# A change to a kernel

A Trainium2 kernel in raw Bass for eight cores. Each change is traced through the code before it is run; then its result is given, and at the end why.

## The inputs

From the reference program:

~~~python
kernel_name = 'mk_recurrent_d1_jaxref_4096_6a0637'
def setup_inputs(seed: int = 0):
    np.random.seed(seed)
    _w = jnp.asarray
    def _L0_attn_setup():
        import math
        import jax, jax.numpy as jnp
        import numpy as np
        B, T, E = (2, 2048, 4096)
        H, HKV = (32, 8)
        DH = E // H
        G = H // HKV
        ROPE_THETA = 500000.0
        ROPE_FACTOR = 32.0
        HI_FREQ_FACTOR = 4.0
        LO_FREQ_FACTOR = 1.0
        ORIG_CTX = 8192
        def _rope_cos_sin(t_len):
            inv_freq = 1.0 / ROPE_THETA ** (jnp.arange(0, DH, 2, dtype=jnp.float32) / DH)
            wavelen = 2.0 * math.pi / inv_freq
            cut_lo = ORIG_CTX / HI_FREQ_FACTOR
            cut_hi = ORIG_CTX / LO_FREQ_FACTOR
            inv_freq = jnp.where(wavelen > cut_hi, inv_freq / ROPE_FACTOR, inv_freq)
            smooth = (ORIG_CTX / wavelen - LO_FREQ_FACTOR) / (HI_FREQ_FACTOR - LO_FREQ_FACTOR)
            smoothed = (1.0 - smooth) * inv_freq / ROPE_FACTOR + smooth * inv_freq
            is_medium = ~(wavelen < cut_hi) & ~(wavelen > cut_lo)
            inv_freq = jnp.where(is_medium, smoothed, inv_freq)
            pos = jnp.arange(t_len, dtype=jnp.float32)
            freqs = pos[:, None] * inv_freq[None, :]
            emb = jnp.concatenate([freqs, freqs], axis=-1)
            return (jnp.cos(emb), jnp.sin(emb))
        def _rotate_half(x):
            x1, x2 = jnp.split(x, 2, axis=-1)
            return jnp.concatenate([-x2, x1], axis=-1)
        key = jax.random.key(seed)
        kx, kq, kk, kv, ko = jax.random.split(key, 5)
        w = lambda k, shape: jax.random.normal(k, shape, jnp.float32) * 0.02
        return {'x': jax.random.normal(kx, (B, T, E), jnp.float32), 'Wq': w(kq, (E, E)), 'Wk': w(kk, (HKV * DH, E)), 'Wv': w(kv, (HKV * DH, E)), 'Wo': w(ko, (E, E))}
    _L0_attn_in = _L0_attn_setup()
    def _L0_ffn_setup():
        import jax, jax.numpy as jnp
        import numpy as np
        ALPHA = 32
        R = 16
        SCALING = ALPHA / R
        key = jax.random.key(seed)
        k1, k2, k3, k4 = jax.random.split(key, 4)
        B_, S, D = (4, 2048, 4096)
        H, r, O = (8, R, 4096)
        x = jax.random.normal(k1, (B_, S, D), dtype=jnp.float32)
        A = jax.random.normal(k2, (H, r, D), dtype=jnp.float32) * 0.02
        Bm = jax.random.normal(k3, (H, O, r), dtype=jnp.float32) * 0.02
        Wr = jax.random.normal(k4, (H, D), dtype=jnp.float32) * 0.02
        br = jnp.zeros((H,), dtype=jnp.float32)
        return {'x': x, 'A': A, 'B': Bm, 'Wr': Wr, 'br': br}
    _L0_ffn_in = _L0_ffn_setup()
    _d = {
        "L0_attn_x": _L0_attn_in["x"],
        "L0_attn_Wq": _L0_attn_in["Wq"],
        "L0_attn_Wk": _L0_attn_in["Wk"],
        "L0_attn_Wv": _L0_attn_in["Wv"],
        "L0_attn_Wo": _L0_attn_in["Wo"],
        "L0_ffn_A": _L0_ffn_in["A"],
        "L0_ffn_B": _L0_ffn_in["B"],
        "L0_ffn_Wr": _L0_ffn_in["Wr"],
        "L0_ffn_br": _L0_ffn_in["br"],
    }
    _x0 = _d["L0_attn_x"]
    _d["L0_attn_x"] = jax.random.normal(jax.random.fold_in(jax.random.key(seed), 1), (8, 2048, 4096), dtype=_x0.dtype)
    del _x0
    return _d
~~~

## The kernel

This version passes the check below. Parts that the changes do not touch are left out, as marked.

~~~python
import math
import numpy as np
from contextlib import ExitStack
import concourse.bass as bass
import concourse.mybir as mybir
from concourse.bass_utils import run_bass_kernel_spmd
F32 = mybir.dt.float32
BF16 = mybir.dt.bfloat16
AF = mybir.ActivationFunctionType
ALU = mybir.AluOpType
AX = mybir.AxisListType
CSHIFT = 12.0
ISQ = 1.0 / math.sqrt(128.0)
LN_EPS = 1e-5
T, E, HKV, GQ = 2048, 4096, 8, 4
NEC = E // 128
TBL = T // 128
TCH = T // 512
# ... lines 19 to 26 stand in the diff
U_V0, U_K0, U_Q0, U_V1 = 0, TBL, TBL + TCH, TBL + 2 * TCH
U_Q1 = 2 * TBL + 2 * TCH
N_DENSE = 1
UNITS += [("q", 1, tc) for tc in range(TCH)]
HEAD_UNITS = {0: list(range(U_Q1 + N_DENSE, U_Q1 + TCH))}
for _hg in range(1, NS):
# ... lines 33 to 39 left out
NU = len(UNITS)
VST, ROPED, _r, _v = {}, {}, 0, [0, 0]
for _u, (_k, _, _) in enumerate(UNITS):
# ... lines 43 to 47 left out
SLICES = [("k", 0), ("q", 0), ("a", 0), ("q", 1)]
for _hg in range(2, NS):
# ... lines 50 to 53 left out
SIDX = {s: i for i, s in enumerate(SLICES)}
UEND = {}
for _u, (_k, _n, _) in enumerate(UNITS):
    if _k != "v":
        UEND[(_k, _n)] = _u + 1
def sl_pieces(s):
    return [(s[0], s[1], q) for q in range(5 if s[0] == "a" else 4)]
PIECES = sl_pieces(("k", 0)) + sl_pieces(("q", 0))
PIECES += [("cos", 0, 0), ("cos", 0, 1), ("sin", 0, 0), ("sin", 0, 1)]
PIECES += [("v", 1, q) for q in range(16)]
PIECES += sl_pieces(("a", 0)) + sl_pieces(("q", 1))
N_A = len(PIECES)
# ... lines 66 to 84 stand in the diff
PIDX = {p: i for i, p in enumerate(PIECES)}
# ... lines 86 to 92 stand in the diff
    _cnt[_s] += 1
    P_SEQ.append(_cnt[_s])
    P_PREV.append(_last[_s])
    _last[_s] = _p
TILES = []
for _hg in range(NS):
    TILES += [(_hg, "A", 0, 0), (_hg, "B", 0, 0)]
# ... lines 100 to 107 stand in the diff
_pr = _mk = 0
for _n, (_hg, _kd, _tq, _f) in enumerate(TILES):
    PR.append(_pr)
# ... lines 111 to 118 left out
H_FIRST = {}
for _n, (_hg, _kd, _tq, _f) in enumerate(TILES):
    if _kd == "A" and _tq == 0:
        H_FIRST[_hg] = _n
H_FIRST[NS] = NT
def place(n):
    hg = max(h for h in range(NS) if H_FIRST[h] <= n)
    return hg, n - H_FIRST[hg]
PLACE = [place(n) for n in range(NT)]
EXPR = {"A": (128, 1024), "B": (256, 640), "F": (0, 1024)}
def parts(kd, tq, f):
    if kd == "A":
        return [(4 * tq, 512, 512, 0), (4 * tq + 1, 128, 384, 128)]
    if kd == "B":
        return [(4 * tq + 2, 256, 256, 256), (4 * tq + 3, 512, 128, 384)]
    return [(2 * f, 0, 512, 0), (2 * f + 1, 512, 512, 0)]
FILL, U_SLOT = [], {}
for _hg in range(NS):
    _mm = [(u, c) for u in HEAD_UNITS[_hg] for c in range(NEC)]
    _n = 24 if _hg else 23
    for _i in range(_n):
        _a, _b = len(_mm) * _i // _n, len(_mm) * (_i + 1) // _n
        FILL.append(_mm[_a:_b])
        for _u, _c in _mm[_a:_b]:
            U_SLOT[_u] = len(FILL) - 1
FILL += [[]] * (NT + LAG - len(FILL))
# ... lines 145 to 156 stand in the diff
    x_tok = dtt("x_tok", [T, E], F32, kind="ExternalInput").ap()
    xT = dtt("xT", [E, T], F32, kind="ExternalInput").ap()
    wq4 = dtt("wq4", [NS, 128, E], F32, kind="ExternalInput").ap()
    wk4 = dtt("wk4", [HKV, 128, E], F32, kind="ExternalInput").ap()
    wv4 = dtt("wv4", [2, 128, 4 * E], F32, kind="ExternalInput").ap()
# ... lines 162 to 171 left out
    ctxs = dtt("ctxs", [TCH, 128, NS * 512], BF16, kind="Internal").ap()
    outT = dtt("outT", [E, T], F32, kind="ExternalOutput").ap()
    with ExitStack() as ctx:
        BASE = (nc.sbuf_base + 31) // 32 * 32
        ST = BASE + 131072
        R = ST + 8192
        CN = R + 71680
        def at(name, off, cols, dt):
            return nc.alloc_sbuf_tensor_at(name, [128, cols], dt, offset=off)
        def sem(name):
            return ctx.enter_context(nc.semaphore(name))
        big = at("big", BASE, NEC * T, BF16)
# ... lines 184 to 194 stand in the diff
        cosb = at("cosb", R + 16896, T, BF16)
        sinb = at("sinb", R + 20992, T, BF16)
        vb = [at("vb0", R + 33280, T, BF16), at("vb1", R + 37376, T, BF16)]
        pT = [at("pT%d" % i, R + 41472 + 2048 * i, 1024, BF16) for i in range(4)]
        sacc = [at("sacc0", R + 49664, 1024, F32), at("sacc1", ST + 4096, 1024, F32)]
        hi = at("hi", R + 53760, 512, BF16)
        lo = at("lo", R + 54784, 512, BF16)
        rd = at("rd", R + 55808, 512, F32)
        ev = [at("ev%d" % i, R + 57856 + 1024 * i, 512, BF16) for i in range(2)]
        t12 = at("t12", R + 68608, 512, BF16)
# ... lines 205 to 213 stand in the diff
        cm2 = at("cm2", CN + 256, 256, BF16)
        ones = at("ones", CN + 768, 128, BF16)
        brr = at("brr", CN + 1024, 8, F32)
        sml = at("sml", CN + 1056, 16, F32)
        bst = [at("bst%d" % i, CN + 1120 + 192 * i, 48, F32) for i in range(2)]
# ... lines 219 to 222 left out
        C_EPS, C_SH, C_MV, C_LN, C_RS, C_NM = 0, 1, 2, 6, 8, 10
        S = [ctx.enter_context(nc.psum_tensor("S%d" % i, [128, 1024], F32)) for i in range(2)]
        P = [ctx.enter_context(nc.psum_tensor("P%d" % i, [128, 512], F32)) for i in range(2)]
        C = [ctx.enter_context(nc.psum_tensor("C%d" % i, [128, 512], F32)) for i in range(2)]
# ... lines 227 to 232 stand in the diff
        ln_d, rs_d, nm_d = sem("ln_d"), sem("rs_d"), sem("nm_d")
        nv, na = sem("nv"), sem("na")
        tr_mm, tr_ev = sem("tr_mm"), sem("tr_ev")
        wv_ld = [sem("wv_ld%d" % i) for i in range(8)]
        wv_c = sem("wv_c")
        w_ld = [sem("w_ld%d" % i) for i in range(4)]
        w_cast = sem("w_cast")
        pj_mm, pj_ev = sem("pj_mm"), sem("pj_ev")
        v_st = [sem("v_st0"), sem("v_st1")]
        v_ld = [sem("v_ld0"), sem("v_ld1")]
        rope_m, rope_d = sem("rope_m"), sem("rope_d")
        aw_mm = sem("aw_mm")
        rt_lg, rt_mx, rt_ex = sem("rt_lg"), sem("rt_mx"), sem("rt_ex")
        rt_rc, rt_sc, lb_d = sem("rt_rc"), sem("rt_sc"), sem("lb_d")
        lt_mm, lt_ev = sem("lt_mm"), sem("lt_ev")
        lw_st, lw_ld = sem("lw_st"), sem("lw_ld")
        sc_mm, act_d, mk_d = sem("sc_mm"), sem("act_d"), sem("mk_d")
        pv_mm = sem("pv_mm")
        sum_d, cb_d, h_d, hl_d = sem("sum_d"), sem("cb_d"), sem("h_d"), sem("hl_d")
        rd_d, cx_d = sem("rd_d"), sem("cx_d")
        ct_st = [sem("ct_st0"), sem("ct_st1")]
        b_ld = [sem("b_ld%d" % i) for i in range(TCH)]
        b2_ld = [sem("b2_ld%d" % i) for i in range(TCH)]
        g_mm, g_act = sem("g_mm"), sem("g_act")
        o_mm, o_mul, o_add = sem("o_mm"), sem("o_mul"), sem("o_add")
        xr_ld = [sem("xr_ld%d" % i) for i in range(4)]
        o_st = [sem("o_st%d" % i) for i in range(4)]
        def bigb(tb, c):
            o = (tb // 4) * NEC * 512 + c * 512 + (tb % 4) * 128
            return big[:, o:o + 128]
        def bigc(tc, c):
            o = tc * NEC * 512 + c * 512
            return big[:, o:o + 512]
# ... lines 266 to 279 left out
        def pdst(p):
            kind, n, q = PIECES[p]
            cs = slice(q * 1024, q * 1024 + pwidth(kind, q))
# ... lines 283 to 289 stand in the diff
                return sinb[:, cs]
            return wb[SIDX[(kind, n)] % 2][:, cs]
        blk = ctx.enter_context(nc.Block("main"))
        @blk.sync
        def _(sp):
            def load_x(xq):
                tb, qq = xq // 4, xq % 4
                if xq >= NXS:
                    otb, oqq = (xq - NXS) // 4, (xq - NXS) % 4
                    if oqq < 3:
# ... lines 300 to 305 stand in the diff
            def load_piece(p):
                s = p_slot(p)
                w = pwidth(PIECES[p][0], PIECES[p][2])
                if P_PREV[p] is not None:
                    sp.wait_ge(w_cast, P_PREV[p] + 1)
                sp.dma_start(out=st[s][:, 0:w], in_=psrc(p)).then_inc(w_ld[s], 16)
# ... lines 312 to 328 stand in the diff
            sp.wait_ge(v_st[1], 16 * VST[U_V0 + 15])
            sp.dma_start(out=vb[0][:, :], in_=vscr[0, :, :]).then_inc(v_ld[0], 16)
# ... lines 331 to 336 stand in the diff
                    ck = 4 * hg + tq
# ... lines 338 to 349 stand in the diff
                    if h >= 2:
                        sp.wait_ge(pv_mm, PR[H_FIRST[GQ * (h - 1)]])
                    if h == 4:
# ... lines 353 to 375 stand in the diff
                    sp.wait_ge(o_add, u - 3)
                sp.dma_start(out=xr[u % 4][:, :], in_=xT[eb * 128:(eb + 1) * 128, tc * 512:(tc + 1) * 512]
                             ).then_inc(xr_ld[u % 4], 16)
            def store_out(u):
                eb, tc = OUNITS[u]
# ... lines 381 to 390 stand in the diff
                if u:
# ... lines 392 to 399 stand in the diff
            for s in range(4):
                sp.wait_ge(o_st[s], 16 * (NO // 4))
        @blk.tensor
        def _(pe):
            def transposes(tb, qq):
                k = 4 * tb + qq
                if qq < 3:
                    pe.wait_ge(nv, 3 * tb + qq + 1)
                else:
                    pe.wait_ge(na, tb + 1)
                if k >= 2:
                    pe.wait_ge(tr_ev, k - 1)
                for cc in range(8):
# ... lines 413 to 425 stand in the diff
                                   start=(c == 0), stop=(c == NEC - 1))
                if qq == 3:
                    mm.then_inc(pj_mm)
            def qk_mm(u, c):
                kind, n, tc = UNITS[u]
                i = SIDX[(kind, n)]
                if c == 0:
                    pe.wait_ge(pj_ev, u - 1)
                if tc == 0 and c % 8 == 0:
                    pe.wait_ge(w_cast, PIDX[(kind, n, c // 8)] + 1)
                mm = pe.matmul(P[u % 2][:, :], wb[i % 2][:, c * 128:(c + 1) * 128], bigc(tc, c),
                               start=(c == 0), stop=(c == NEC - 1))
# ... lines 438 to 453 stand in the diff
            for tb in range(TBL):
                for qq in range(4):
                    v_part(U_V1 + tb, qq)
            def low_t(tb):
                pe.wait_ge(lb_d, tb + 1)
# ... lines 459 to 461 left out
            for tb in range(TBL):
                if tb >= 4:
                    pe.wait_ge(lb_d, tb - 3)
                for c in range(NEC):
                    if tb == 0:
                        pe.wait_ge(w_cast, PIDX[("a", 0, (c * AWN + AWN - 1) // 1024)] + 1)
                    mm = pe.matmul(sbank(tb % 4)[:, 0:AWN], bigb(tb, c), wb[0][:, c * AWN:(c + 1) * AWN],
                                   start=(c == 0), stop=(c == NEC - 1))
                mm.then_inc(aw_mm)
                if tb >= 3:
                    low_t(tb - 3)
            for u in range(U_Q1, U_Q1 + N_DENSE):
                for c in range(NEC):
# ... lines 475 to 505 stand in the diff
                    h, ck = hg // GQ, 4 * hg + tq
                    if kd == "A":
                        if ck >= 2:
                            pe.wait_ge(cx_d, ck - 1)
                        else:
                            pe.wait_ge(lt_ev, TBL)
                        if tq == 0 and hg % GQ == 0:
                            pe.wait_ge(v_ld[h % 2], 16 * (h // 2 + 1))
                    pe.wait_ge(act_d, m + 1)
                    if kd in "AB":
                        pe.wait_ge(mk_d, MK[m])
# ... lines 517 to 564 stand in the diff
                        if k2 == "a":
                            v.wait_ge(aw_mm, TBL)
                        elif k2 == "o":
                            v.wait_ge(o_mm, O_END[n2])
                        else:
                            v.wait_ge(pj_mm, UEND[(k2, n2)])
                if kind == "cos" and q == 0:
                    v.wait_ge(tr_mm, 4 * TBL)
                if kind == "v" and q == 0:
                    v.wait_ge(pj_mm, U_V0 + TBL)
                v.wait_ge(w_ld[s], 16 * P_SEQ[p])
                w = pwidth(kind, q)
                v.tensor_copy(pdst(p), st[s][:, 0:w]).then_inc(w_cast)
            def rope(u):
                kind, n, tc = UNITS[u]
                dst = (kb if kind == "k" else qb)[n % 2]
                src = ev[u % 2]
                cs = slice(tc * 512, (tc + 1) * 512)
                v.wait_ge(pj_ev, u + 1)
                if ROPED[u] > 1:
                    v.wait_ge(rope_d, ROPED[u] - 1)
                v.tensor_tensor(t12[0:64, :], src[64:128, :], sinb[64:128, cs], ALU.mult)
                v.tensor_tensor(t12[64:128, :], src[0:64, :], sinb[0:64, cs], ALU.mult)
                v.tensor_tensor(dst[:, cs], src[:, :], cosb[:, cs], ALU.mult).then_inc(rope_m)
                v.wait_ge(rope_m, ROPED[u])
                v.tensor_tensor(dst[:, cs], dst[:, cs], t12[:, :], ALU.add).then_inc(rope_d)
            v.memset(sml[:, C_EPS:C_EPS + 1], LN_EPS)
            v.memset(sml[:, C_SH:C_SH + 1], -CSHIFT)
            v.memset(ones[:, :], 1.0)
# ... lines 594 to 611 stand in the diff
                for qq in range(3):
                    xq = 4 * tb + qq
                    if tb:
# ... lines 615 to 625 stand in the diff
            for k in range(8):
                rope(U_K0 + k)
                cast_piece(PIDX[("v", 1, 2 * k)])
# ... lines 629 to 631 left out
            for tb in range(TBL + 1):
# ... lines 633 to 638 left out
                if tb:
# ... lines 640 to 646 left out
                    v.tensor_scalar(sc8[b][:, :], ex[b][:, :], rtv[:, 4 + b:5 + b], 8.0,
                                    ALU.mult, ALU.mult).then_inc(rt_sc)
                    v.wait_ge(rt_sc, t + 1)
                    if t >= 4:
                        v.wait_ge(lt_mm, t - 3)
                    v.tensor_tensor(lowb[t % 4].rearrange("p (h r) -> p h r", r=16),
                                    sbank(t % 4)[:, 0:128].rearrange("p (h r) -> p h r", r=16),
# ... lines 654 to 660 stand in the diff
                    sa = sacc[ck % 2]
                    p = pT[PR[n] % 4]
                    if kd == "A":
                        if ck >= 2:
                            v.wait_ge(hl_d, ck - 1)
# ... lines 666 to 677 left out
                    if n in LAST_OF:
                        v.wait_ge(sum_d, PR[n] + 1)
                        v.tensor_tensor(sa[:, 0:512], sa[:, 0:512], sa[:, 512:1024], ALU.add).then_inc(cb_d)
                        v.wait_ge(cb_d, ck + 1)
                        if ck:
                            v.wait_ge(sc_mm, D_AT[ck - 1] + 1)
                            v.wait_ge(hl_d, ck)
# ... lines 685 to 713 stand in the diff
        def _(a):
            a.preload_act_table_set("natural_log_exp_and_others")
            def evac(u):
                if u >= 2:
                    if UNITS[u - 2][0] == "v":
                        a.wait_ge(v_st[u % 2], 16 * VST[u - 2])
# ... lines 720 to 726 stand in the diff
                a.dma_start(out=vscr[4 * half:4 * half + 4, :, tb * 128:(tb + 1) * 128].rearrange("h p d -> p h d"),
                            in_=ev[u % 2].rearrange("p (h d) -> p h d", d=128)).then_inc(v_st[u % 2], 16)
            def norm_scale(tb):
                b = tb % 2
                a.wait_ge(mv_d, tb + 1)
                a.activation(sml[:, C_LN + b:C_LN + b + 1], sml[:, C_MV + 2 * b + 1:C_MV + 2 * b + 2], AF.Ln,
                             bias=sml[:, C_EPS:C_EPS + 1], scale=1.0).then_inc(ln_d)
# ... lines 734 to 749 stand in the diff
                        a.wait_ge(wv_c, 8)
                    o = (tb // 4) * NEC * 512 + qq * 8 * 512
# ... lines 752 to 758 stand in the diff
            store_v(U_V0 + TBL - 1)
            for u in range(U_K0, U_V1):
                evac(u)
# ... lines 762 to 780 left out
            for n in range(NT + 1):
                if n < NT:
# ... lines 783 to 791 left out
                    else:
                        if PR[n] >= 4:
                            a.wait_ge(pv_mm, PR[n] - 3)
                            a.wait_ge(sum_d, PR[n] - 3)
                        e0, e1 = EXPR[kd]
# ... lines 797 to 821 stand in the diff
                g_.tensor_add(ob[u % 4][:, :], ob[u % 4][:, :], xr[u % 4][:, :]).then_inc(o_add)
    return nc
def _rope_tables(T):
# ... lines 825 to 851 left out
        wv4=np.ascontiguousarray(np.asarray(Wv, f).reshape(2, 512, NEC, 128).transpose(0, 3, 2, 1)
                                 .reshape(2, 128, NEC * 512)),
# ... lines 854 to 877 left out
~~~

## The check

Each version is built for the chip and then run in the instruction-level simulator with its race detector on. The run must end, and the outputs must be finite and agree with the reference within bounds. A version can fail by a data race, a semaphore race, a deadlock, NaN or inf, wrong values, a read of memory that it has not written, or a refusal by the build. The simulator fills memory that was never written with NaN and refuses most reads of bytes that still belong to an earlier tile.

## Change 1, to the kernel above

~~~diff
--- before.py
+++ after.py
@@ -19,8 +19,9 @@
 NJ = T // 128
 NS = HKV * GQ
 LAG = 2
-NXS = 6
+NXS = 8
 AWN = 136
+NVB = 6
 UNITS = [("v", 0, tb) for tb in range(TBL)]
 UNITS += [("k", 0, tc) for tc in range(TCH)] + [("q", 0, tc) for tc in range(TCH)]
 UNITS += [("v", 1, tb) for tb in range(TBL)]
@@ -66,19 +67,24 @@
 HEAD_CASTS = {}
 for _hg in range(NS):
     if _hg == NS - 1:
-        _p = [("b", 0, q) for q in range(4)] + sl_pieces(("o", 1))
-        _at = (2, 5, 8, 11, 14, 16, 18, 20)
+        _p = sl_pieces(("o", 1))
+        _at = (2, 6, 12, 18)
     elif _hg % GQ == GQ - 1:
         _i = SIDX[("q", _hg + 1)]
         _p = sl_pieces(SLICES[_i]) + sl_pieces(SLICES[_i + 1])
-        _at = (1, 3, 5, 8, 14, 16, 18, 21)
+        _at = (2, 5, 7, 10, 13, 17, 19, 22)
     else:
         _i = SIDX[("q", _hg + 1)]
         _p = sl_pieces(SLICES[_i + 1])
-        _at = (3, 8, 13, 18)
+        _at = (5, 10, 13, 19)
+        if _hg == NS - 3:
+            _p = [_p[0], ("b", 0, 0), _p[1], ("b", 0, 1), _p[2], _p[3]]
+            _at = (2, 5, 10, 13, 17, 20)
     for _a, _x in zip(_at, _p):
         HEAD_CASTS[(_hg, _a)] = len(PIECES)
         PIECES.append(_x)
+N_H = len(PIECES)
+PIECES += [("b", 0, 2), ("b", 0, 3)]
 N_B = len(PIECES)
 for _eb in range(2, NEC):
     PIECES += sl_pieces(("o", _eb))
@@ -86,7 +92,9 @@
 def p_slot(p):
     if p < N_A:
         return p % 2
-    return 0 if p < N_B else PIECES[p][2]
+    if p < N_H:
+        return 0
+    return p - N_H if p < N_B else PIECES[p][2]
 P_SEQ, P_PREV, _cnt, _last = [], [], [0, 0, 0, 0], [None] * 4
 for _p in range(len(PIECES)):
     _s = p_slot(_p)
@@ -100,8 +108,8 @@
     if _hg:
         TILES += [(_hg - 1, "D", 3, 0)]
     for _tq in range(1, 4):
-        TILES += [(_hg, "A", _tq, 0), (_hg, "B", _tq, 0), (_hg, "D", _tq - 1, 0)]
-        TILES += [(_hg, "F", _tq, f) for f in range(2 * _tq)]
+        TILES += [(_hg, "A", _tq, 0), (_hg, "B", _tq, 0), (_hg, "F", _tq, 0), (_hg, "D", _tq - 1, 0)]
+        TILES += [(_hg, "F", _tq, f) for f in range(1, 2 * _tq)]
 TILES += [(NS - 1, "D", 3, 0)]
 NT = len(TILES)
 PR, MK, LASTP, D_AT = [], [], {}, {}
@@ -145,12 +153,15 @@
 U_AT = {}
 for _u, _n in U_SLOT.items():
     U_AT[_n] = _u
-OUNITS = [(eb, tc) for tc in range(TCH) for eb in range(2)]
-OUNITS += [(eb, tc) for eb in range(2, NEC) for tc in range(TCH)]
+OUNITS = [(eb, tc) for eb in range(NEC) for tc in range(TCH)]
 NO = len(OUNITS)
-O_END = {}
-for _u, (_eb, _) in enumerate(OUNITS):
-    O_END[_eb] = _u + 1
+O_END = {eb: TCH * (eb + 1) for eb in range(NEC)}
+NOF = 2
+OFILL = [[] for _ in range(NT + LAG)]
+_mm = [(u, c) for u in range(NOF) for c in range(NS - 2)]
+for _i in range(23):
+    OFILL[H_FIRST[NS - 1] + _i] = _mm[46 * _i // 23:46 * (_i + 1) // 23]
+OFILL[NT - 2] = OFILL[NT - 2] + _mm[46:]
 def build_nc():
     nc = bass.Bass("TRN2", target_bir_lowering=False)
     dtt = nc.dram_tensor
@@ -184,11 +195,11 @@
         wvst = at("wvst", BASE + 65536, 16384, F32)
         st = [at("st0", ST, 1024, F32), at("st1", ST + 4096, 1024, F32),
               at("st2", R + 25088, 1024, F32), at("st3", R + 29184, 1024, F32)]
-        xs = [at("xs%d" % i, R + 4096 * i, 1024, F32) for i in range(4)]
-        xs += [at("xs4", ST, 1024, F32), at("xs5", ST + 4096, 1024, F32)]
+        xs = [at("xs%d" % i, o, 1024, F32) for i, o in enumerate(
+            (ST, ST + 4096, R + 59904, R + 64000, R, R + 4096, R + 8192, R + 12288))]
         xn = [at("xn%d" % i, R + 16896 + 2048 * i, 1024, BF16) for i in range(4)]
         wv = at("wv", R + 25088, 16384, BF16)
-        cstage = at("cstage", R + 59904, 384, F32)
+        cstage = at("cstage", R + 8192, 384, F32)
         kb = [at("kb0", R, T, BF16), at("kb1", R + 25088, T, BF16)]
         qb = [at("qb0", R + 4096, T, BF16), at("qb1", R + 29184, T, BF16)]
         wb = [at("wb0", R + 59904, NEC * AWN, BF16), at("wb1", R + 8192, NEC * AWN, BF16)]
@@ -205,9 +216,9 @@
         ctst = [at("ctst%d" % i, R + 69632 + 1024 * i, 512, BF16) for i in range(2)]
         lowb = [at("lowb%d" % i, R + 69632 + 256 * i, 128, BF16) for i in range(4)]
         lowt = at("lowt", R + 25088, T, BF16)
-        lows = at("lows", R, T, BF16)
-        bcb = at("bcb", R + 16896, E, BF16)
-        xr = [at("xr%d" % i, R + (33280, 35328, 4096, 6144)[i], 512, F32) for i in range(4)]
+        lows = at("lows", R + 33280, T, BF16)
+        bcb = [at("bcb0", R, 2048, BF16), at("bcb1", R + 16896, 2048, BF16)]
+        xr = [at("xr%d" % i, R + (4096, 6144, 20992, 23040)[i], 512, F32) for i in range(4)]
         gs = [at("gs%d" % i, R + 41472 + 2048 * i, 512, F32) for i in range(4)]
         ob = [at("ob%d" % i, R + 49664 + 2048 * i, 512, F32) for i in range(4)]
         idb = at("idb", CN, 128, BF16)
@@ -227,6 +238,10 @@
         Cb = [c.bitcast(BF16) for c in C]
         def sbank(k):
             return S[k // 2][:, (k % 2) * 512:(k % 2) * 512 + 512]
+        def vbank(u):
+            return sbank(u - 2) if 2 <= u < NVB else P[u % 2][:, :]
+        def obank(u):
+            return P[u % 6][:, :] if u % 6 < 2 else sbank(u % 6 - 2)
         c_ld, c_cast = sem("c_ld"), sem("c_cast")
         x_ld = [sem("x_ld%d" % i) for i in range(NXS)]
         st_d, mv_d = sem("st_d"), sem("mv_d")
@@ -283,7 +298,7 @@
             if kind == "v":
                 return wv[:, cs]
             if kind == "b":
-                return bcb[:, cs]
+                return bcb[q // 2][:, q % 2 * 1024:q % 2 * 1024 + 1024]
             if kind == "cos":
                 return cosb[:, cs]
             if kind == "sin":
@@ -300,6 +315,8 @@
                         sp.wait_ge(nv, 3 * otb + oqq + 1)
                     else:
                         sp.wait_ge(na, otb + 1)
+                if xq == 6:
+                    sp.wait_ge(c_cast, 2)
                 sp.dma_start(out=xs[xq % NXS][:, :],
                              in_=x_tok[tb * 128:(tb + 1) * 128, qq * 1024:(qq + 1) * 1024]
                              ).then_inc(x_ld[xq % NXS], 16)
@@ -312,17 +329,20 @@
             sp.dma_start(out=cstage[:, 0:128], in_=identf[:, :]).then_inc(c_ld, 16)
             sp.dma_start(out=cstage[:, 128:384], in_=cmaskf[:, :]).then_inc(c_ld, 16)
             sp.dma_start(out=brr[:, :], in_=brh[:, :]).then_inc(c_ld, 16)
+            def load_wv(i):
+                sp.dma_start(out=wvst[:, i * 2048:(i + 1) * 2048],
+                             in_=wv4[0, :, i * 2048:(i + 1) * 2048]).then_inc(wv_ld[i], 16)
             for xq in range(NXS):
                 load_x(xq)
-            for i in range(8):
-                sp.dma_start(out=wvst[:, i * 2048:(i + 1) * 2048],
-                             in_=wv4[0, :, i * 2048:(i + 1) * 2048]).then_inc(wv_ld[i], 16)
-            for xq in range(NXS, 4 * TBL):
-                load_x(xq)
-            sp.wait_ge(nv, 3 * 14 + 3)
-            load_piece(0)
-            sp.wait_ge(na, 15)
-            for p in range(1, N_A):
+            for i in range(4):
+                load_wv(i)
+            for tb in range(2, TBL):
+                for qq in range(4):
+                    load_x(4 * tb + qq)
+                if tb < 6:
+                    load_wv(tb + 2)
+            sp.wait_ge(nv, 3 * 14 + 2)
+            for p in range(N_A):
                 load_piece(p)
             sp.wait_ge(pj_mm, U_V1 + TBL)
             sp.wait_ge(v_st[0], 16 * VST[U_V0 + 14])
@@ -331,6 +351,13 @@
             load_piece(N_A)
             sp.wait_ge(lt_ev, TBL)
             sp.dma_start(out=lowd[:, :], in_=lowt[:, :]).then_inc(lw_st, 16)
+            def load_last(tc):
+                sp.wait_ge(ct_st[tc % 2], 16 * (2 * (NS - 1) + tc // 2 + 1))
+                if tc == 0:
+                    sp.wait_ge(pj_mm, NU)
+                o = tc * NEC * 512 + (NS - 2) * 512
+                sp.dma_start(out=big[:, o:o + 1024], in_=ctxs[tc, :, (NS - 2) * 512:NS * 512]
+                             ).then_inc(b2_ld[tc], 16)
             for n in range(NT + 1):
                 if n and TILES[n - 1][1] == "D":
                     hg, _, tq, _ = TILES[n - 1]
@@ -338,12 +365,17 @@
                     sp.wait_ge(cx_d, ck + 1)
                     sp.dma_start(out=ctxs[tq, :, hg * 512:(hg + 1) * 512], in_=ctst[ck % 2][:, :]
                                  ).then_inc(ct_st[ck % 2], 16)
+                    if hg == NS - 1:
+                        if tq:
+                            load_last(tq - 1)
+                        if tq == 3:
+                            load_last(3)
                 if n == NT:
                     break
                 ph, pi = PLACE[n]
                 if (ph, pi) in HEAD_CASTS:
                     p = HEAD_CASTS[(ph, pi)] + 1
-                    if p < N_B:
+                    if p < N_H:
                         load_piece(p)
                 if ph % GQ == 1 and pi == 5 and ph // GQ + 1 < HKV:
                     h = ph // GQ + 1
@@ -353,23 +385,10 @@
                         sp.wait_ge(v_st[0], 16 * VST[U_V1 + 14])
                         sp.wait_ge(v_st[1], 16 * VST[U_V1 + 15])
                     sp.dma_start(out=vb[h % 2][:, :], in_=vscr[h, :, :]).then_inc(v_ld[h % 2], 16)
-                for tc in range(TCH):
-                    if (ph, pi) == ((NS - 2, 8), (NS - 2, 14), (NS - 2, 20), (NS - 1, 1))[tc]:
-                        sp.wait_ge(pj_mm, UEND[("q", NS - 1)] - TCH + tc + 1)
-                        if tc == 0:
-                            sp.wait_ge(ct_st[0], 16 * 2 * (NS - 2))
-                            sp.wait_ge(ct_st[1], 16 * 2 * (NS - 2))
-                        o = tc * NEC * 512
-                        sp.dma_start(out=big[:, o:o + (NS - 2) * 512], in_=ctxs[tc, :, 0:(NS - 2) * 512]
-                                     ).then_inc(b_ld[tc], 16)
-                if (ph, pi) == (NS - 1, 3):
+                if (ph, pi) == (NS - 3, 9):
+                    sp.wait_ge(pv_mm, PR[H_FIRST[NS - GQ]])
                     sp.wait_ge(lw_st, 16)
                     sp.dma_start(out=lows[:, :], in_=lowd[:, :]).then_inc(lw_ld, 16)
-            for tc in range(TCH):
-                sp.wait_ge(ct_st[tc % 2], 16 * (2 * (NS - 1) + tc // 2 + 1))
-                o = tc * NEC * 512 + (NS - 2) * 512
-                sp.dma_start(out=big[:, o:o + 1024], in_=ctxs[tc, :, (NS - 2) * 512:NS * 512]
-                             ).then_inc(b2_ld[tc], 16)
             def load_xr(u):
                 eb, tc = OUNITS[u]
                 if u >= 4:
@@ -381,10 +400,13 @@
                 sp.wait_ge(o_add, u + 1)
                 sp.dma_start(out=outT[eb * 128:(eb + 1) * 128, tc * 512:(tc + 1) * 512], in_=ob[u % 4][:, :]
                              ).then_inc(o_st[u % 4], 16)
+            sp.wait_ge(rope_d, ROPED[NU - 1])
+            sp.wait_ge(sc_mm, NT)
             for u in range(3):
                 load_xr(u)
+            load_piece(N_H)
             sp.wait_ge(hl_d, 4 * NS)
-            sp.wait_ge(sc_mm, NT)
+            load_piece(N_H + 1)
             for p in range(N_B, N_B + 4):
                 load_piece(p)
             for u in range(NO):
@@ -392,8 +414,8 @@
                     store_out(u - 1)
                 if u + 3 < NO:
                     load_xr(u + 3)
-                if u >= 8:
-                    p = N_B + 4 + (u - 8)
+                if u >= 4:
+                    p = N_B + u
                     if p < len(PIECES):
                         load_piece(p)
             store_out(NO - 1)
@@ -413,13 +435,21 @@
                     mm = pe.transpose(Cb[k % 2][:, cc * 128:(cc + 1) * 128],
                                       xn[qq][:, cc * 128:(cc + 1) * 128], idb[:])
                 mm.then_inc(tr_mm)
+            def v_piece(tb, i):
+                u = U_V0 + tb
+                if i % 2 == 0:
+                    pe.wait_ge(tr_ev, 4 * tb + i // 2 + 1)
+                pe.wait_ge(wv_c, i + 1)
+                for c in range(4 * i, 4 * i + 4):
+                    mm = pe.matmul(vbank(u), bigb(tb, c), wv[:, c * 512:(c + 1) * 512],
+                                   start=(c == 0), stop=(c == NEC - 1))
+                if i == 7:
+                    mm.then_inc(pj_mm)
             def v_part(u, qq):
                 _, half, tb = UNITS[u]
-                if qq == 0 and u >= 2:
+                if qq == 0:
                     pe.wait_ge(pj_ev, u - 1)
                 for c in range(8 * qq, 8 * qq + 8):
-                    if half == 0 and tb == 0 and c % 4 == 0:
-                        pe.wait_ge(wv_c, c // 4 + 1)
                     if half == 1 and tb == 0 and c % 2 == 0:
                         pe.wait_ge(w_cast, PIDX[("v", 1, c // 2)] + 1)
                     mm = pe.matmul(P[u % 2][:, :], bigb(tb, c), wv[:, c * 512:(c + 1) * 512],
@@ -438,16 +468,27 @@
                 if c == NEC - 1:
                     mm.then_inc(pj_mm)
             pe.wait_ge(c_cast, 2)
-            for tb in range(TBL + 1):
+            for tb in range(2):
                 for qq in range(4):
+                    transposes(tb, qq)
+            for i in range(4):
+                for tb in range(2):
+                    v_piece(tb, i)
+            for tb in range(2, NVB):
+                for qq in range(4):
+                    transposes(tb, qq)
+                    if qq:
+                        for i in range(2 * qq - 2, min(2 * qq, tb + 2)):
+                            v_piece(tb, i)
+                for t in range(tb + 1):
+                    v_piece(t, tb + 2)
+            for tb in range(NVB, TBL + 1):
+                for qq in range(4):
+                    if tb > NVB:
+                        pe.wait_ge(tr_ev, 4 * (tb - 1) + qq + 1)
+                        v_part(U_V0 + tb - 1, qq)
                     if tb < TBL:
                         transposes(tb, qq)
-                    if tb:
-                        if tb < TBL:
-                            pass
-                        if qq == 0:
-                            pe.wait_ge(tr_ev, 4 * tb)
-                        v_part(U_V0 + tb - 1, qq)
             for u in range(U_K0, U_V1):
                 for c in range(NEC):
                     qk_mm(u, c)
@@ -475,31 +516,54 @@
                     qk_mm(u, c)
             for tb in range(TBL - 3, TBL):
                 low_t(tb)
+            def o_part(u, c):
+                eb, tc = OUNITS[u]
+                if c == 0:
+                    if u < NOF:
+                        pe.wait_ge(pj_ev, NU - 1 + u)
+                    elif u < 6:
+                        pe.wait_ge(act_d, NT)
+                    else:
+                        pe.wait_ge(o_mul, u - 5)
+                if tc == 0 and c % 8 == 0:
+                    pe.wait_ge(w_cast, PIDX[("o", eb, c // 8)] + 1)
+                if eb == 0 and c == 0:
+                    pe.wait_ge(b_ld[tc], 16)
+                if eb == 0 and c == NS - 2:
+                    pe.wait_ge(b2_ld[tc], 16)
+                mm = pe.matmul(obank(u), wb[SIDX[("o", eb)] % 2][:, c * 128:(c + 1) * 128], bigc(tc, c),
+                               start=(c == 0), stop=(c == NEC - 1))
+                if c == NEC - 1:
+                    mm.then_inc(o_mm)
+            def scores(n):
+                hg, kd, tq, f = TILES[n]
+                h, ck = hg // GQ, 4 * hg + tq
+                if n < 2:
+                    pe.wait_ge(lb_d, TBL)
+                else:
+                    pe.wait_ge(act_d, n - 1)
+                if kd == "D":
+                    pe.wait_ge(hl_d, ck + 1)
+                    pe.matmul(S[n % 2][:, 0:512], ones[:], hi[:, :], start=True, stop=False)
+                    pe.matmul(S[n % 2][:, 0:512], ones[:], lo[:, :], start=False, stop=True
+                              ).then_inc(sc_mm)
+                else:
+                    if kd == "A":
+                        pe.wait_ge(rope_d, ROPED[UEND[("q", hg)] - TCH + tq])
+                        pe.wait_ge(rope_d, ROPED[UEND[("k", h)] - TCH + tq])
+                    for j, o, w, t0 in parts(kd, tq, f):
+                        mm = pe.matmul(S[n % 2][:, o:o + w], kb[h % 2][:, j * 128:(j + 1) * 128],
+                                       qb[hg % 2][:, tq * 512 + t0:tq * 512 + t0 + w],
+                                       start=True, stop=True)
+                    mm.then_inc(sc_mm)
             for n in range(NT + LAG):
-                if n < NT:
-                    hg, kd, tq, f = TILES[n]
-                    h, ck = hg // GQ, 4 * hg + tq
-                    if n < 2:
-                        pe.wait_ge(lb_d, TBL)
-                    else:
-                        pe.wait_ge(act_d, n - 1)
-                    if kd == "D":
-                        pe.wait_ge(hl_d, ck + 1)
-                        pe.matmul(S[n % 2][:, 0:512], ones[:], hi[:, :], start=True, stop=False)
-                        pe.matmul(S[n % 2][:, 0:512], ones[:], lo[:, :], start=False, stop=True
-                                  ).then_inc(sc_mm)
-                    else:
-                        if kd == "A":
-                            pe.wait_ge(rope_d, ROPED[UEND[("q", hg)] - TCH + tq])
-                            pe.wait_ge(rope_d, ROPED[UEND[("k", h)] - TCH + tq])
-                        for j, o, w, t0 in parts(kd, tq, f):
-                            mm = pe.matmul(S[n % 2][:, o:o + w], kb[h % 2][:, j * 128:(j + 1) * 128],
-                                           qb[hg % 2][:, tq * 512 + t0:tq * 512 + t0 + w],
-                                           start=True, stop=True)
-                        mm.then_inc(sc_mm)
+                if n < NT - 1:
+                    scores(n)
                 fl = FILL[n]
                 for u, c in fl[:len(fl) // 2]:
                     qk_mm(u, c)
+                for u, c in OFILL[n][:len(OFILL[n]) // 2]:
+                    o_part(u, c)
                 m = n - LAG
                 if m >= 0 and TILES[m][1] != "D":
                     hg, kd, tq, f = TILES[m]
@@ -517,48 +581,45 @@
                     for j, o, w, t0 in parts(kd, tq, f):
                         mm = pe.matmul(C[ck % 2][:, t0:t0 + w], vb[h % 2][:, j * 128:(j + 1) * 128],
                                        pT[PR[m] % 4][:, o:o + w], start=(j == 4 * tq),
-                                       stop=(m == LASTP[ck] and t0 + w == 512 and j == parts(kd, tq, f)[1][0]))
+                                       stop=(m == LASTP[ck] and j == parts(kd, tq, f)[1][0]))
                     mm.then_inc(pv_mm)
                 for u, c in fl[len(fl) // 2:]:
                     qk_mm(u, c)
+                for u, c in OFILL[n][len(OFILL[n]) // 2:]:
+                    o_part(u, c)
+            scores(NT - 1)
             def gate(u):
                 eb, tc = OUNITS[u]
                 if u >= 2:
                     pe.wait_ge(g_act, u - 1)
                 else:
-                    pe.wait_ge(pj_ev, NU)
-                pe.matmul(P[u % 2][:, :], bcb[:, eb * 128:(eb + 1) * 128], lows[:, tc * 512:(tc + 1) * 512],
-                          start=True, stop=True).then_inc(g_mm)
-            pe.wait_ge(w_cast, PIDX[("b", 0, 3)] + 1)
+                    pe.wait_ge(cx_d, 4 * NS - 1 + u)
+                pe.matmul(C[u % 2][:, :], bcb[eb // 16][:, eb % 16 * 128:eb % 16 * 128 + 128],
+                          lows[:, tc * 512:(tc + 1) * 512], start=True, stop=True).then_inc(g_mm)
             pe.wait_ge(lw_ld, 16)
+            pe.wait_ge(w_cast, PIDX[("b", 0, 1)] + 1)
             gate(0)
-            for u in range(NO):
-                eb, tc = OUNITS[u]
-                if u + 1 < NO:
-                    gate(u + 1)
-                if u >= 4:
-                    pe.wait_ge(o_mul, u - 3)
-                else:
-                    pe.wait_ge(act_d, NT)
-                i = SIDX[("o", eb)]
+            for u in range(NOF):
+                for c in range(NS - 2, NEC):
+                    o_part(u, c)
+            gate(1)
+            for u in range(NOF, NO):
                 for c in range(NEC):
-                    if tc == 0 and c % 8 == 0:
-                        pe.wait_ge(w_cast, PIDX[("o", eb, c // 8)] + 1)
-                    if u < 8 and eb == 0 and c == 0:
-                        pe.wait_ge(b_ld[tc], 16)
-                    if u < 8 and eb == 0 and c == NS - 2:
-                        pe.wait_ge(b2_ld[tc], 16)
-                    mm = pe.matmul(sbank(u % 4), wb[i % 2][:, c * 128:(c + 1) * 128], bigc(tc, c),
-                                   start=(c == 0), stop=(c == NEC - 1))
-                mm.then_inc(o_mm)
+                    if c == NEC // 2:
+                        if u == TCH * 16:
+                            pe.wait_ge(w_cast, PIDX[("b", 0, 3)] + 1)
+                        gate(u)
+                    o_part(u, c)
         @blk.vector
         def _(v):
             def cast_piece(p):
                 kind, n, q = PIECES[p]
                 s = p_slot(p)
+                if p == N_H:
+                    v.wait_ge(w_cast, N_H)
                 if q == 0 and (kind, n) in SIDX:
                     i = SIDX[(kind, n)]
-                    if i == 1:
+                    if i <= 1:
                         v.wait_ge(na, TBL)
                     if i >= 2:
                         k2, n2 = SLICES[i - 2]
@@ -594,18 +655,22 @@
             v.wait_ge(c_ld, 48)
             v.tensor_copy(idb[:, :], cstage[:, 0:128]).then_inc(c_cast)
             v.tensor_copy(cm2[:, :], cstage[:, 128:384]).then_inc(c_cast)
+            def stats(tb, qq):
+                xq = 4 * tb + qq
+                b = tb % 2
+                v.wait_ge(x_ld[xq % NXS], 16 * (xq // NXS + 1))
+                for q in range(2):
+                    k6 = (qq * 2 + q) * 6
+                    bn = v.bn_stats(bst[b][:, k6:k6 + 6], xs[xq % NXS][:, q * 512:(q + 1) * 512])
+                if qq == 3:
+                    bn.then_inc(st_d)
+                    v.wait_ge(st_d, tb + 1)
+                    v.bn_aggr(sml[:, C_MV + 2 * b:C_MV + 2 * b + 2], bst[b][:, :]).then_inc(mv_d)
+            for qq in range(4):
+                stats(0, qq)
             for tb in range(TBL):
                 b = tb % 2
                 mv, rs, nm = C_MV + 2 * b, C_RS + b, C_NM + b
-                for qq in range(4):
-                    xq = 4 * tb + qq
-                    v.wait_ge(x_ld[xq % NXS], 16 * (xq // NXS + 1))
-                    for q in range(2):
-                        k6 = (qq * 2 + q) * 6
-                        bn = v.bn_stats(bst[b][:, k6:k6 + 6], xs[xq % NXS][:, q * 512:(q + 1) * 512])
-                bn.then_inc(st_d)
-                v.wait_ge(st_d, tb + 1)
-                v.bn_aggr(sml[:, mv:mv + 2], bst[b][:, :]).then_inc(mv_d)
                 v.wait_ge(rs_d, tb + 1)
                 v.scalar_tensor_tensor(sml[:, nm:nm + 1], sml[:, mv:mv + 1], -1.0,
                                        sml[:, rs:rs + 1], ALU.mult, ALU.mult).then_inc(nm_d)
@@ -615,11 +680,10 @@
                         v.wait_ge(tr_mm, 4 * (tb - 1) + qq + 1)
                     v.tensor_scalar(xn[qq][:, :], xs[xq % NXS][:, :], sml[:, mv:mv + 1],
                                     sml[:, rs:rs + 1], ALU.subtract, ALU.mult).then_inc(nv)
-                if tb == 0:
-                    for i in range(8):
-                        v.wait_ge(wv_ld[i], 16)
-                        v.tensor_copy(wv[:, i * 2048:(i + 1) * 2048],
-                                      wvst[:, i * 2048:(i + 1) * 2048]).then_inc(wv_c)
+                    if tb + 1 < TBL:
+                        stats(tb + 1, qq)
+                if tb + 1 < TBL:
+                    stats(tb + 1, 3)
             for p in range(PIDX[("v", 1, 0)]):
                 cast_piece(p)
             v.wait_ge(w_cast, PIDX[("sin", 0, 1)] + 1)
@@ -654,7 +718,15 @@
                                     sc8[b][:, :].unsqueeze(2).broadcast_to([128, 8, 16]), ALU.mult).then_inc(lb_d)
             for u in range(U_Q1, U_Q1 + N_DENSE):
                 rope(u)
-            for n in range(NT + 2):
+            for n in range(NT + 1):
+                if n and TILES[n - 1][1] == "D":
+                    hg, _, tq, _ = TILES[n - 1]
+                    ck = 4 * hg + tq
+                    v.wait_ge(rd_d, ck + 1)
+                    v.wait_ge(pv_mm, PR[LASTP[ck]] + 1)
+                    if ck >= 2:
+                        v.wait_ge(ct_st[ck % 2], 16 * (ck // 2))
+                    v.tensor_tensor(ctst[ck % 2][:, :], C[ck % 2][:, :], rd[:, :], ALU.mult).then_inc(cx_d)
                 if n < NT and TILES[n][1] != "D":
                     hg, kd, tq, f = TILES[n]
                     ck = 4 * hg + tq
@@ -685,29 +757,21 @@
                         v.tensor_copy(hi[:, :], sa[:, 0:512]).then_inc(h_d)
                         v.wait_ge(h_d, ck + 1)
                         v.tensor_tensor(lo[:, :], sa[:, 0:512], hi[:, :], ALU.subtract).then_inc(hl_d)
-                if n and n - 1 < NT and TILES[n - 1][1] == "D":
-                    hg, _, tq, _ = TILES[n - 1]
-                    ck = 4 * hg + tq
-                    v.wait_ge(rd_d, ck + 1)
-                    v.wait_ge(pv_mm, PR[LASTP[ck]] + 1)
-                    if ck >= 2:
-                        v.wait_ge(ct_st[ck % 2], 16 * (ck // 2))
-                    v.tensor_tensor(ctst[ck % 2][:, :], C[ck % 2][:, :], rd[:, :], ALU.mult).then_inc(cx_d)
-                if n >= 2 and n - 2 in U_AT:
-                    rope(U_AT[n - 2])
-                if n < NT and PLACE[n] in HEAD_CASTS:
-                    cast_piece(HEAD_CASTS[PLACE[n]])
+                if n >= 4 and n - 4 in U_AT:
+                    rope(U_AT[n - 4])
+            v.wait_ge(hl_d, 4 * NS)
+            v.wait_ge(cx_d, 4 * NS)
             for u in range(NO):
                 v.wait_ge(o_mm, u + 1)
                 v.wait_ge(g_act, u + 1)
                 if u >= 4:
                     v.wait_ge(o_st[u % 4], 16 * (u // 4))
-                v.tensor_tensor(ob[u % 4][:, :], sbank(u % 4), gs[u % 4][:, :], ALU.mult).then_inc(o_mul)
-                if u == 6:
-                    for p in range(N_B, N_B + 4):
+                v.tensor_tensor(ob[u % 4][:, :], obank(u), gs[u % 4][:, :], ALU.mult).then_inc(o_mul)
+                if u == 1:
+                    for p in range(N_H, N_B):
                         cast_piece(p)
-                if u >= 7:
-                    p = N_B + 4 + (u - 7)
+                if u >= 3:
+                    p = N_B + (u - 3)
                     if p < len(PIECES):
                         cast_piece(p)
         @blk.scalar
@@ -720,7 +784,7 @@
                     else:
                         a.wait_ge(rope_d, ROPED[u - 2])
                 a.wait_ge(pj_mm, u + 1)
-                a.copy(ev[u % 2][:, :], P[u % 2][:, :]).then_inc(pj_ev)
+                a.copy(ev[u % 2][:, :], vbank(u)).then_inc(pj_ev)
             def store_v(u):
                 _, half, tb = UNITS[u]
                 a.wait_ge(pj_ev, u + 1)
@@ -734,16 +798,19 @@
                 a.wait_ge(ln_d, tb + 1)
                 a.activation(sml[:, C_RS + b:C_RS + b + 1], sml[:, C_LN + b:C_LN + b + 1], AF.Exp,
                              bias=0.0, scale=-0.5).then_inc(rs_d)
-            for tb in range(TBL):
+            def norm_quarter(tb):
                 b = tb % 2
-                norm_scale(tb)
-                xq = 4 * tb + 3
                 a.wait_ge(nm_d, tb + 1)
                 if tb:
                     a.wait_ge(tr_mm, 4 * tb)
-                a.activation(xn[3][:, :], xs[xq % NXS][:, :], AF.Identity, bias=sml[:, C_NM + b:C_NM + b + 1],
-                             scale=sml[:, C_RS + b:C_RS + b + 1]).then_inc(na)
+                a.activation(xn[3][:, :], xs[(4 * tb + 3) % NXS][:, :], AF.Identity,
+                             bias=sml[:, C_NM + b:C_NM + b + 1], scale=sml[:, C_RS + b:C_RS + b + 1]).then_inc(na)
+            norm_scale(0)
+            norm_quarter(0)
+            for tb in range(TBL):
                 for qq in range(4):
+                    if qq == 2 and tb + 1 < TBL:
+                        norm_scale(tb + 1)
                     k = 4 * tb + qq
                     a.wait_ge(tr_mm, k + 1)
                     if k == 32:
@@ -752,7 +819,13 @@
                     dst = big[:, o:o + 4096].rearrange("p (c t) -> p c t", t=512)
                     a.copy(dst[:, :, (tb % 4) * 128:(tb % 4) * 128 + 128],
                            Cb[k % 2].rearrange("p (c t) -> p c t", t=128)).then_inc(tr_ev)
-                if tb:
+                if tb + 1 < TBL:
+                    norm_quarter(tb + 1)
+                if tb == NVB - 1:
+                    for u in range(U_V0, U_V0 + NVB):
+                        evac(u)
+                        store_v(u)
+                if tb > NVB:
                     evac(U_V0 + tb - 1)
                     store_v(U_V0 + tb - 1)
             evac(U_V0 + TBL - 1)
@@ -797,25 +870,52 @@
                         a.activation(pT[PR[n] % 4][:, e0:e1], S[n % 2][:, e0:e1], AF.Exp,
                                      bias=sml[:, C_SH:C_SH + 1], scale=ISQ).then_inc(act_d)
                 if n and n - 1 in U_AT:
-                    evac(U_AT[n - 1])
+                    u = U_AT[n - 1]
+                    evac(u)
+                    if UNITS[u][0:2] == ("q", NS - 1):
+                        tc = UNITS[u][2]
+                        if tc == 0:
+                            a.wait_ge(ct_st[0], 16 * 2 * (NS - 2))
+                            a.wait_ge(ct_st[1], 16 * 2 * (NS - 2))
+                        o = tc * NEC * 512
+                        a.dma_start(out=big[:, o:o + (NS - 2) * 512], in_=ctxs[tc, :, 0:(NS - 2) * 512]
+                                    ).then_inc(b_ld[tc], 16)
             a.wait_ge(pv_mm, PR[NT - 1])
+            a.wait_ge(sum_d, PR[NT - 1])
             a.preload_act_table_set("silu_and_others")
             for u in range(NO):
                 a.wait_ge(g_mm, u + 1)
                 if u >= 4:
                     a.wait_ge(o_mul, u - 3)
-                a.activation(gs[u % 4][:, :], P[u % 2][:, :], AF.Silu, bias=0.0, scale=2.0).then_inc(g_act)
+                a.activation(gs[u % 4][:, :], C[u % 2][:, :], AF.Silu, bias=0.0, scale=2.0).then_inc(g_act)
         @blk.gpsimd
         def _(g_):
+            for i in range(8):
+                g_.wait_ge(wv_ld[i], 16)
+                g_.tensor_copy(wv[:, i * 2048:(i + 1) * 2048], wvst[:, i * 2048:(i + 1) * 2048]).then_inc(wv_c)
+            def cast_piece(p):
+                kind, n, q = PIECES[p]
+                if p == N_A:
+                    g_.wait_ge(w_cast, N_A)
+                if q == 0 and (kind, n) in SIDX:
+                    k2, n2 = SLICES[SIDX[(kind, n)] - 2]
+                    if k2 == "a":
+                        g_.wait_ge(aw_mm, TBL)
+                    else:
+                        g_.wait_ge(pj_mm, UEND[(k2, n2)])
+                g_.wait_ge(w_ld[0], 16 * P_SEQ[p])
+                g_.tensor_copy(pdst(p), st[0][:, :]).then_inc(w_cast)
             for n in range(NT):
                 hg, kd, tq, f = TILES[n]
-                if kd not in "AB":
-                    continue
-                p = pT[PR[n] % 4]
-                o, s = (128, 384) if kd == "A" else (256, 256)
-                g_.wait_ge(act_d, n + 1)
-                d = p[:, o:o + 2 * s].rearrange("p (k t) -> p k t", t=s)[:, :, 0:128]
-                g_.tensor_tensor(d, d, cm2.rearrange("p (k t) -> p k t", t=128), ALU.mult).then_inc(mk_d)
+                if kd in "AB":
+                    p = pT[PR[n] % 4]
+                    o, s = (128, 384) if kd == "A" else (256, 256)
+                    g_.wait_ge(act_d, n + 1)
+                    d = p[:, o:o + 2 * s].rearrange("p (k t) -> p k t", t=s)[:, :, 0:128]
+                    g_.tensor_tensor(d, d, cm2.rearrange("p (k t) -> p k t", t=128), ALU.mult).then_inc(mk_d)
+                if PLACE[n] in HEAD_CASTS:
+                    g_.wait_ge(act_d, n + 1)
+                    cast_piece(HEAD_CASTS[PLACE[n]])
             for u in range(NO):
                 g_.wait_ge(o_mul, u + 1)
                 g_.wait_ge(xr_ld[u % 4], 16 * (u // 4 + 1))
~~~

### Trace

1. Hunks in the diff's order.
- Constants and schedules: NXS 8, NVB 6, new `HEAD_CASTS` positions, N_H, `p_slot`. D tiles now come after F0. OUNITS is plain eb-major, with O_END and OFILL to match.
- SBUF: xs, cstage, lows, bcb (two halves) and xr move.
- PSUM: `vbank` (P0, P1, S banks 0-3) and `obank` (six banks).
- Sync: x and wv loads interleave, and the lows load and `load_last` move earlier.
- PE: `v_piece` runs for the first six token blocks, `o_part` partly in the last head, the last `scores` after the loop, and gates in C.
- Vector: stats run one block ahead, the cx multiply goes first, ropes are two tiles later, and head casts are removed.
- Scalar: evacuation through `vbank`, and b_ld DMAs.
- GpSimd: the wv casts and the head casts.

2. Do the new x slots collide? xs0/1 are ST and ST+4096, xs2/3 are R+59904..68096, and xs4..7 are R..16384. xn starts at R+16896, wv spans 25088..57856, ev ends at 59904. cstage at R+8192 lies in xs6, and `if xq == 6: sp.wait_ge(c_cast, 2)` covers it. wb0 lies over xs2/xs3, and `if i <= 1: v.wait_ge(na, TBL)` now covers k0. Pieces 0 and 1 go to st0/st1 = xs0/xs1, last used as xq 56 and 57. The wait `nv >= 44` means that both are normalised. Closed.

3. Can the look-ahead hang? Scalar at tb, qq 2 waits `mv_d` tb+2. Vector gives it after nv of tb and the x load of tb+1, which needs only nv and na of tb-1. nv of tb needs tr_mm of tb-1. Each wait points to earlier work, so there is no cycle.

4. Does `v_piece` cover all eight pieces for every early block? Piece i covers c 4i..4i+3.
- Blocks 0, 1: i 0..3 first, then `for t in range(tb + 1): v_piece(t, tb + 2)` gives i=4 (tb 2), 5, 6, 7 (tb 5). Complete.
- tb=2: `range(2 * qq - 2, min(2 * qq, tb + 2))` gives 0,1; 2,3; none. The later loops give 4,5,6,7. Complete.
- tb=3: qq 3 gives range(4,5), so 0..4, then 5,6,7. Complete.
- tb=4: qq 3 gives range(4,6), so 0..5, then 6,7. Complete.
- tb=5: qq 1 gives 0,1, qq 2 gives 2,3, qq 3 gives range(4, min(6,7)) = 4,5. The closing loop then calls `v_piece(5, 7)`. No call has (5, 6).

5. Is block 5 piece 6 issued elsewhere? The next loop starts at NVB=6, and `v_part(U_V0 + tb - 1, qq)` runs only for tb > 6, so its first unit is 6. Nothing adds c 24..27 for unit 5. Bank S[1] upper half gets start at c=0, 28 of the 32 matmuls, stop at c=31, and `if i == 7` raises pj_mm. By the Trainium skill on PSUM, matmuls after the first add where the written bit is set, so the bank holds a finite but short sum. No wait notices it, because pj_mm still reaches 6.

6. Size of the fault: V for tokens 640..767, heads 0..3, misses 512 of 4096 input channels, about an eighth of the variance or 35 percent of the value. Every query from 640 on attends to these rows. vscr row blocks are stored from ev by `store_v`, so the error goes to all consumers. Half 1 uses `v_part` with all four quarters and is right, so the error touches four of eight key heads.

7. Evacuation order: at tb=5 scalar copies units 0..5 after pj_mm, with v_st reuse of ev. `v_part(6)` waits pj_ev 5, so P0 is free. S banks are reused much later, behind pj_ev waits. Closed.

8. Casts on GpSimd: `if p == N_A: g_.wait_ge(w_cast, N_A)`, and Vector later has `if p == N_H: v.wait_ge(w_cast, N_H)`. The increments of w_cast stay in piece order. Each slot-0 load waits for the previous cast. In a head with hg%4==3, the second slice is cast from position 13, after the four k units end in slot 11 (the SLICES tail is left out; this order is assumed). No hang seen.

9. bcb0 is kb0, written in head 29 after act_d. kb0 served key head 6, whose last scores precede. lows is vb0, guarded by `pv_mm, PR[H_FIRST[NS - GQ]]`. bcb1 is cosb, written by Vector after all ropes. xr is qb0 and sinb, behind rope_d and sc_mm. Closed.

10. Attention order: B at offset 1 of a head waits for the D at offset 2. PE issues that D once hl_d of the earlier chunk and tile 0's exp are done, so it does not cycle. A rope four tiles late ends at offset 3 of the next head at the latest, and A of tq=3 needs it at offset 15.

11. Output phase: NU=192, so output unit 0 on P0 waits pj_ev 191 and unit 1 waits 192. b_ld for chunk 0 follows evacuation of q31 tc 0 and 60 stores of each parity. load_last counts 63 and 64 match the stores. Units 2..5 wait act_d NT, and unit 6 on waits `o_mul, u - 5`. Gates in C wait cx_d 127 and 128. Bank reuse is ordered.

12. Tail casts: Vector at u=1 casts the b halves, which frees the loads of eb 2. At u=3, o_mm 4 equals O_END[0], so wb is free. PE at u=8 needs casts made at u=3..6. gs over pT is guarded by pv_mm and the added sum_d wait. Closed.

13. Ranking: the missing `v_piece(5, 6)` is certain on every schedule and raises no race, hang or NaN. Other steps closed. The one doubt is how loose the bounds are, since the residual x dilutes an attention error. The forecast is wrong values: finite outputs that differ for tokens from 640 on.

Verdict before the run: it gives wrong values (chance of passing: 13 in 100).

### Result

The version failed with a data race.

~~~text
RaceCondition: Single-core race (core 0)
READ(big_43) without proper synchronization with prior op WRITE(big_43) which is Activation instruction #44, but this READ is only synchronized with Activation instructions through #43.
Prior Instruction I-25493 : ACT TensorCopy out=[dt.bfloat16@big_43_set+28800:[[65536, 128], [512, 8], [1, 128]]] in=[dt.bfloat16@C1_set:[[1024, 128], [1, 1024]]]  update:S[tr_ev]++1
Current Instruction I-2185 :  PE Matmult out=[dt.float32@S1_set+512:[[1024, 128], [1, 512]]] in=[dt.bfloat16@wv_61_set+14336:[[16384, 128], [1, 512]], dt.bfloat16@big_43_set+30848:[[65536, 128], [1, 128]]] start_tensor_calc=False stop_tensor_calc=False tile_size=(128, 128) tile_position=(0, 0) 
~~~

## Trying a fix

Steps 4 and 5 found it: `v_piece(5, 6)` is never issued. The even piece also carries the wait for `tr_ev` 24. The matmul at `wv_61` offset 14336 (c=28, piece 7) reads `big_43` behind only `tr_ev` 23, so it races Activation instruction #44, contrary to step 13's prediction of no race.

~~~diff
--- before.py
+++ after.py
@@ -481,4 +481,6 @@
                         for i in range(2 * qq - 2, min(2 * qq, tb + 2)):
                             v_piece(tb, i)
+                for i in range(6, tb + 2):
+                    v_piece(tb, i)
                 for t in range(tb + 1):
                     v_piece(t, tb + 2)
~~~

The added range is empty for blocks 2 to 4 and holds only 6 for block 5. That piece waits for `tr_ev` 24 and `wv_c` 7, then adds c 24 to 27 before piece 7, so both the ordering and the sum are complete. Block 5's last evacuation needs nothing later from PE, and wv piece 6 was already awaited at block 4, so no cycle arises. The main risk is a second fault in the moved buffers or the output phase, hidden by this early stop. Chance of passing: 77 in 100.

The patched version passed the check.

The run confirms that issuing `v_piece(5, 6)` ahead of piece 7 clears the race and that the outputs agree within bounds; the patched version was not run on a chip. This cures the fault: it restores the missing wait and the four matmuls, adds no other order and gives up no part of the change. Widening the bound `min(2 * qq, tb + 2)` at qq 3 of block 5 would be another place to mend.

## Why change 1 failed

The deciding rule comes from the Trainium skill's overview: engines run in parallel and are ordered only through semaphores. Before the change, `pe.wait_ge(tr_ev, 4 * tb)` stood ahead of each whole unit, so one wait covered the reads of `big` by all 32 of its matmuls. On a chip PE could read `big` before the copy lands, and by the code the sum lacks chunks 24..27 in any case (not run).

The trace in hindsight. Step 5 counted only the four matmuls of the missing call. It wrote "No wait notices it, because pj_mm still reaches 6", and step 13 added "raises no race". Both assumed that a dropped call loses arithmetic only. The printed `if i % 2 == 0:` shows that odd pieces inherit their `tr_ev` wait from the even piece before them. The next wait for 24, in `transposes(6, 1)`, comes after piece 7, and `transposes(5, 3)`, with k = 23, waits only for 22. The race is met before any output could be compared. The short sum of steps 5 and 6 follows from the same omission, and the patched version does not have it.

To carry over. When a loop split drops a call that both computes and waits, recompute which semaphore value later calls still inherit, especially where the wait is issued only on alternate indices.
